# A change to a kernel

A Trainium2 kernel in raw Bass. Each change is traced through the code before it is run; then its result is given, and at the end why.

## The inputs

From the reference program:

~~~python
kernel_name = 'mk_early_fusion_embed_d1_tok_img1024_r4_af8871'
~~~

The reference program's inputs, by name, type and shape:

~~~text
x: float32 [32, 96, 96, 3]
x_txt: int32 [32, 32]
L0_tok_W_proj: float32 [256, 768]
L0_tok_b_proj: float32 [256]
L0_tok_pos_emb: float32 [36, 256]
L0_txt_weights: float32 [1026, 256]
L0_attn_W_x: float32 [512, 256]
L0_attn_b_x: float32 [512]
L0_attn_W_g: float32 [512, 256]
L0_attn_b_g: float32 [512]
L0_attn_conv_w: float32 [512, 1, 3]
L0_attn_conv_b: float32 [512]
L0_attn_A_raw: float32 [512, 16]
L0_attn_B_ssm: float32 [512, 16]
L0_attn_C_ssm: float32 [512, 16]
L0_attn_W_dt: float32 [512, 256]
L0_attn_b_dt: float32 [512]
L0_attn_W_out: float32 [256, 512]
L0_attn_b_out: float32 [256]
L0_attn_ln_g: float32 [256]
L0_attn_ln_b: float32 [256]
L0_ffn_router_w: float32 [4, 256]
L0_ffn_rn_g: float32 [256]
L0_ffn_rn_b: float32 [256]
L0_ffn_w1: float32 [4, 256, 512]
L0_ffn_ln_g: float32 [4, 512]
L0_ffn_ln_b: float32 [4, 512]
L0_ffn_w2: float32 [4, 512, 256]
L0_ffn_on_g: float32 [256]
L0_ffn_on_b: float32 [256]
~~~

## The kernel

This version passes the check below. Parts that the changes do not touch are left out, as marked.

~~~python
from contextlib import ExitStack
import concourse.bass as bass
from concourse import mybir
F32 = mybir.dt.float32
F32R = mybir.dt.float32r
I32 = mybir.dt.int32
U32 = mybir.dt.uint32
ALU = mybir.AluOpType
ACT = mybir.ActivationFunctionType
AX = mybir.AxisListType.X
P = 128
def build_kernel(nc, ins, out):
    B, IMG, _, CH = ins["x"].shape
    LT = ins["x_txt"].shape[1]
    D, PD = ins["L0_tok_W_proj"].shape
    PS = 16
    HP = IMG // PS
    LI = HP * HP
    L = LI + LT
    H, S = ins["L0_attn_A_raw"].shape
    E, _, HF = ins["L0_ffn_w1"].shape
    N = L * B
    NT = N // P
    TPT = P // B
    EARLY, LATEST = range(0, 2), range(15, NT)
    PARTS = [range(2, 9), range(9, 15)]
    NTI = LI // TPT
    DC, HC = D // P, H // P
    EPS = 1e-5
    BLOCKS = [(n, min(512, N - n)) for n in range(0, N, 512)]
    NB = len(BLOCKS)
    GB = B // 2
    ROWS = GB * HP
    CK = PD // P
    KT = CK // 2
    PWC = PS * CH
    NH0 = NT - NTI
    QN, QH = 16, H // HC // 16
    QC = QH * HC
    NBLK = [(2 * P * len(t) + E * (P - 1)) // P for t in PARTS]
    FIRST = [0, NBLK[0]]
    STRIDE = [len(t) + 1 for t in PARTS]
    NONE = [E * n for n in STRIDE]
    NK = sum(NBLK)
    TAB = (max(NBLK) + 3) // 4 * 4
    DEEP = 8
    FILL = 11
    FILLS = sum((n + FILL) // FILL for n in NONE)
    DX = D + 2
    LR = (L + 15) // 16 * 16
    stack = ExitStack()
    with stack:
        def sb(name, shape, dt=F32):
            return stack.enter_context(nc.sbuf_tensor(name, shape, dt))
        sems = {}
        def sem(name):
            if name not in sems:
                sems[name] = stack.enter_context(nc.semaphore(name))
            return sems[name]
        ident = sb("ident", [P, P])
        vec = sb("vec", [P, 52])
# ... lines 62 to 122 left out
        base = (nc.sbuf_base + 63) // 64 * 64
        def at(name, shape, offset, dt=F32):
            return nc.alloc_sbuf_tensor_at(name, shape, dt, offset=offset)
        def size(*shape):
            n = 4
            for s in shape:
                n *= s
            return (n + 63) // 64 * 64
        def place(start, end, *wanted):
            got = []
            for name, shape, *dt in wanted:
                got.append(at(name, shape, start, *dt))
                start += size(*shape[1:])
            assert start <= end, (wanted[-1][0], start, end)
            return got
# ... lines 138 to 144 left out
        TOP = nc.sbuf_usable_end
# ... lines 146 to 149 left out
        WT = place(R2, R3, *[(f"WT{w}_{v}", [P, DC, H], F32R) for w in ("dt", "x", "g") for v in ("hi", "lo")])
        WT = [WT[0:2], WT[2:4], WT[4:6]]
        AUX = R1 + size(NT, D) + size(NT, DX)
        assert AUX >= R2
        Wo, zjunk, rwt, w1_lo, w1_hi, w2, ong_b, onb_b, ysb, before, beats, ties, ranks, lastk, etab, rowr, toid, tally, sl0, sl1, sl = place(
            AUX, R4, ("Wo", [P, HC, D]), ("zjunk", [P, 2, D]), ("rwt", [E, D]), ("w1_lo", [P, E, DC, HF], F32R),
            ("w1_hi", [P, E, DC, HF], F32R), ("w2", [P, E, HC, D]), ("ong_b", [P, D]), ("onb_b", [P, D]), ("ysb", [P, 2, D]), ("before", [P, E, E]), ("beats", [P, 5, E, E]),
            ("ties", [P, 5, E, E]), ("ranks", [P, 5, E]), ("lastk", [P, 4, E]), ("etab", [1, 48], I32),
            ("rowr", [1, 48], I32), ("toid", [P, 8], U32), ("tally", [P, NT + 2, E]),
            ("sl0", [P, 5, E]), ("sl1", [P, 2, 5]), ("sl", [P, 2, 5, E]))
        RAW = AUX + size(HC, D) + size(2, D) + size(D)
        assert AUX + size(HC, D) + size(2, D) + size(D) <= R2 + 2 * size(DC, H) and RAW + size(E, DC, HF) <= R3
        w1raw = at("w1raw", [P, E, DC, HF], RAW)
        XI, pT_lo1, pT_hi, WpT_hi, WpT_lo, Wpr, Wr0, Wr1, Wr2 = place(
            R3, R5, ("XI", [ROWS, 2, HP, PD]), ("pT_lo1", [P, KT, LI, B], F32R), ("pT_hi", [P, CK, LI, B], F32R),
            ("WpT_hi", [P, CK, D], F32R), ("WpT_lo", [P, CK, D], F32R), ("Wpr", [P, DC, PD]), ("Wr0", [P, HC, D]),
            ("Wr1", [P, HC, D]), ("Wr2", [P, HC, D]))
# ... lines 167 to 170 left out
        posD, tabl, tabl_hi, tabl_lo = place(
            R2 + 4 * size(DC, H), R3, ("posD", [B, LT, B], F32R), ("tabl", [LT + 2, D]), ("tabl_hi", [P, D], F32R),
            ("tabl_lo", [P, D], F32R))
        spt, spj = place(R4, R5, ("spt", [P, 4, 512]), ("spj", [P, 2, 512]))
        yT, r1, h0r, xb, xg, bT_hi, bT_lo, hn = place(
            R4 + size(P, L), R5, ("yT", [P, 2, HC, P]),
            ("r1", [P, 4, D]), ("h0r", [P, 4, D]), ("xb", [P, 3, D]), ("xg", [P, 4, DX]), ("bT_hi", [P, 2, DC, P], F32R),
            ("bT_lo", [P, 2, DC, P], F32R), ("hn", [P, 2, HF]))
        got, acc = place(R4, R4 + size(P, L), ("got", [P, DEEP, 2, D]), ("acc", [P, DEEP, D]))
        OH, posb, posb_hi, posb_lo, sel, h0s, xs, tok, tf, zrow = place(
            R5, R6, ("OH", [P, LT * B], F32R), ("posb", [LI, D]), ("posb_hi", [P, D], F32R), ("posb_lo", [P, D], F32R),
            ("sel", [P, LI, B], F32R), ("h0s", [P, NH0, D]), ("xs", [P, 2, D]), ("tok", [B, LT], I32), ("tf", [B, 8, LT]),
            ("zrow", [QN, (L - 1) * QC // 4]))
# ... lines 184 to 188 left out
        TOEP = [0, 1, 2, 3, 0, 1, 2, 3, 0, 1, 2, 4, 5, 6, 7, 0]
# ... lines 190 to 207 left out
        h0d = nc.dram_tensor("h0_spill", [NT, P, D], F32).ap()
        xsd = [nc.dram_tensor(f"sorted_x{p}", [(NONE[p] + 1) * P, DX], F32).ap() for p in range(2)]
        yd = nc.dram_tensor("expert_y", [2 * N + NK * P, D], F32).ap()
        kpd = nc.dram_tensor("ssm_kernels", [QN, LR + L - 1, QC], F32).ap()
        bank = [stack.enter_context(nc.psum_tensor(f"bank{i}", [P, 512], F32)) for i in range(8)]
        x = ins["x"]
        img = x.rearrange("(g b) (hp py) w c -> g (b hp) py (w c)", g=2, py=PS)
        w_dram = [ins[n].rearrange("(c p) d -> p c d", p=P) for n in ("L0_attn_W_dt", "L0_attn_W_x", "L0_attn_W_g")]
        def rows(name):
            a = ins[name]
            while len(a.shape) > 1:
                a = a.rearrange("a b -> (a b)")
            return a.rearrange("(r p) -> r p", p=P)
        def vecs(name):
            first = 0
            for n in VECS:
                count = rows(n).shape[0]
                if n == name:
                    return first, count
                first += count
        VECS = ["L0_attn_b_x", "L0_attn_b_g", "L0_attn_b_dt", "L0_attn_conv_b", "L0_ffn_rn_g", "L0_ffn_rn_b",
                "L0_ffn_ln_g", "L0_ffn_ln_b"]
        NV = sum(rows(n).shape[0] for n in VECS)
        bx0, bg0, bdt0, cb0, rng0, rnb0, lng0, lnb0 = (vecs(n)[0] for n in VECS)
        state = lambda n: ins[n].rearrange("(c p) s -> p c s", p=P)
        TILE_ORDER = list(range(NTI, NT)) + list(range(NTI))
        BLOCK_ORDER = [3, 4, 0, 1, 2]
        H0_OUT = [(0, NH0), (NH0, NH0 + 3), (NH0 + 3, NH0 + 6), (NH0 + 6, NT)]
        def ready_tiles(nb):
            t0, t1 = BLOCKS[nb][0] // P, (BLOCKS[nb][0] + BLOCKS[nb][1]) // P
            return 1 + max(TILE_ORDER.index(t) for t in range(t0, t1))
        PREP = [("pos", 0), ("pos", 1), ("vec",)] + [("wp", c) for c in range(0, CK, 2)]
        IMAGES = [("img", half, g, wp) for g in range(2) for wp in range(HP) for half in range(2)]
        WEIGHTS = [("w", w, dc) for w in range(3) for dc in range(DC)]
        A_RING = PREP + IMAGES + WEIGHTS
        LAST_IMAGES = (len(PREP) + len(IMAGES) - 2, len(PREP) + len(IMAGES) - 1)
        A_STEPS = [("ring", q) for q in range(len(PREP))]
        ahead = list(range(len(PREP), len(A_RING)))
        for k in range(NT + 3):
            A_STEPS += [(f"a{s + 1}", TILE_ORDER[k - s]) for s in (3, 2, 1, 0) if 0 <= k - s < NT]
            count = 3 if k < NH0 else 1
            A_STEPS += [("ring", q) for q in ahead[:count]]
            ahead = ahead[count:]
            if k in (NT, NT + 1):
                A_STEPS.append(("dt", k - NT))
        assert not ahead
        FB = [list(range(i, min(i + 2, NT))) for i in range(0, NT, 2)]
# ... lines 255 to 258 left out
        TOKENS = [range(0, PARTS[1].start), range(PARTS[1].start, NT)]
        dense_of = lambda t: t if t < len(EARLY) else len(EARLY) + t - LATEST.start
        BLK = ([("early", t, e) for t in EARLY for e in range(E)] + [("sorted", k) for k in range(NK)]
# ... lines 262 to 272 left out
        def before_in(bank_of, i):
            return max((n for n in range(i) if bank_of(n) == bank_of(i)), default=-1)
# ... lines 275 to 279 left out
        RG = [range(0, 4), range(4, 9), range(9, 13), range(13, NT)]
# ... lines 281 to 283 left out
        BY_TILE = ["h0in", "yT", "xb", "h0b", "out", "x2T", "lgm", "gat", "fin"]
        BY_GROUP = ["lg", "sel", "rank"]
        BY_PART = ["table", "rel", "wts"]
        BLOCKWISE = ["load", "b1", "b2", "rs", "b3", "b4", "regs"]
        NAMES = {
# ... lines 289 to 294 left out
        STEPS = {
# ... lines 296 to 319 left out
        def there(who, kind, i):
            if kind in ("load", "regs") or (who == "pool" and kind in ("b1", "b4")):
                return BLK[i][0] == "sorted" and (kind != "regs" or (sort_of(i) - FIRST[block_part(sort_of(i))]) % 8 == 0)
            if kind == "b1":
                return new_rows(i) and (who != "pe" or BLK[i][0] != "early")
            if kind in ("scat", "gat"):
                return PARTS[0].start <= i < PARTS[1].stop
            return True
        def instances(who, kind):
            count = len(BLK) if kind in BLOCKWISE else NT if kind in BY_TILE + ["scat"] else len(RG) if kind in BY_GROUP else E if kind == "w1s" else 2 if kind in BY_PART else len(FB)
            return iter([i for i in range(count) if there(who, kind, i)])
        def order(who):
            left = {kind: instances(who, kind) for kind in NAMES[who].values()}
            return [(NAMES[who][step], next(left[NAMES[who][step]])) for step in STEPS[who]]
        CONSTS_AT = 8
        AHEAD = 4
        SV = 2 * QN // HC
# ... lines 337 to 339 left out
        def woven(j, nbs):
            v0 = SV * (j - 2)
            return [s for nb in nbs for s in proj(j, [nb]) + ssm(v0 + min(2 * nb, SV), v0 + min(2 * nb + 2, SV))]
        LATE = 2 * SV
        C_STEPS = (proj(1, range(NB)) + turns(0) + [("kT",)] + proj(2, range(NB)) + ssm(0, 4) + turns(1)
# ... lines 345 to 348 left out
        C_RING = [s for s in C_STEPS if s[0] not in ("proj", "ssm")]
        quads = lambda a: a.rearrange("p (m q) -> p q m", q=HC)
        def reached(nb, lag):
            n0, w = BLOCKS[nb]
            return max(0, n0 - lag * B), (N if nb == NB - 1 else n0 + w - lag * B)
        def c_reader(q):
            kind = C_RING[q][0]
            turn = kind == "uT" and (C_RING[q][1] < HC - 1 or C_RING[q][2] % 2 == 0)
            return "act" if kind == "wo" or turn else "dve"
        def y_reader(v):
            return "dve" if v >= LATE and v % 2 else "act"
        def y_read(v):
            who = y_reader(v)
            return who, sum(y_reader(k) == who for k in range(v + 1))
        def c_read(q):
            who = c_reader(q)
            return who, sum(c_reader(k) == who for k in range(q + 1))
        def gathered(t):
            return [k for k in range(PARTS[0].start, PARTS[1].stop) if k % DEEP == t % DEEP]
        def store(eng, i):
            if aside(i):
                eng.wait_ge(sem("result_pool"), sum(1 for t in range(i + 1) if aside(t)))
            else:
                eng.wait_ge(sem("result"), sum(1 for t in range(i + 1) if not aside(t)))
            eng.dma_start(out[:, TPT * i:TPT * (i + 1), :].rearrange("b t d -> t b d"), acc[:, i % DEEP, :]).then_inc(
                sem(f"out_stored{i % DEEP}"), 16)
        def h0_out(eng):
            for n in range(len(H0_OUT)):
                eng.wait_ge(sem(f"h0_stored{n}"), 32 if n == len(H0_OUT) - 1 else 16)
        def split3(pe, out_ap, a_hi, a_lo, b_hi, b_lo, start, stop):
            pe.matmul(out_ap, a_hi, b_hi, start=start, stop=False)
            pe.matmul(out_ap, a_hi, b_lo, start=False, stop=False)
            return pe.matmul(out_ap, a_lo, b_hi, start=False, stop=stop)
        def copy_b(act, o, i, bias):
            return act.activation(o, i, ACT.Identity, bias=bias)
        def log1p(act, q):
            w = BLOCKS[BLOCK_ORDER[q // HC]][1]
            act.wait_ge(sem("dt_exp"), q + 1)
            act.activation(spt[:, q % 4, 0:w], spt[:, q % 4, 0:w], ACT.Ln, bias=onec[:]).then_inc(sem("dt_ln"), 1)
        def patches(ps):
            return ps[:, 0:KT * ROWS].rearrange("p (k b hp) -> p k hp b", k=KT, hp=HP)
        def patches_hi(half, g, wp):
            return pT_hi[:].rearrange("p c (hp wp) b -> p c hp wp b", wp=HP)[
                :, half * KT:(half + 1) * KT, :, wp, g * GB:(g + 1) * GB]
        def lo_chunk(c):
            return pT_lo[0][:, c, 0:LI * B] if c < KT else pT_lo1[:, c - KT].rearrange("p t b -> p (t b)")
        def patches_lo(half, g, wp):
            a = pT_lo[0][:, 0:KT, 0:LI * B] if half == 0 else pT_lo1[:].rearrange("p c t b -> p c (t b)")
            return a.rearrange("p c (hp wp b) -> p c hp wp b", hp=HP, wp=HP)[:, :, :, wp, g * GB:(g + 1) * GB]
        def turned(eng, step, who):
            q = C_RING.index(step)
            if c_reader(q) != who:
                return
            _, j, k = step
            eng.wait_ge(sem("c_ps"), q + 1)
            if j >= 2:
                eng.wait_ge(sem("ssm_mm"), SV * (j - 1))
            dst = U2[:, j % 2, :, 4 * k:4 * k + 4]
            src = bank[4 + q % 2][0:L, :].rearrange("p (b h) -> p h b", b=4)
            ins_ = (eng.activation(dst, src, ACT.Identity) if who == "act" else eng.tensor_copy(dst, src))
            ins_.then_inc(sem(f"c_read_{who}"), 1)
        def rows_bank(i):
            return router_bank(group_of(BLK[i][1])) if BLK[i][0] == "early" else bank[0]
        def spread(a, w):
            return a.rearrange("p (t o) -> p t o", o=1).broadcast_to([P, w, E])
        block = stack.enter_context(nc.Block())
        @block.sync
        def _(sp):
            sp.dma_start(tok[:], ins["x_txt"]).then_inc(sem("tok_in"), 16)
            at_row = 0
            for n in VECS:
                a = rows(n)
                sp.dma_start(vec_rows[at_row:at_row + a.shape[0], :], a).then_inc(sem("vecs_in"), 16)
                at_row += a.shape[0]
            sp.dma_start(tabl[:], ins["L0_txt_weights"][0:LT + 2, :]).then_inc(sem("table_in"), 16)
            for g in range(2):
                for wp in range(HP):
                    sp.dma_start(XI[:, g, wp].rearrange("p (y k) -> p y k", k=PWC),
                                 img[g][:, :, wp * PWC:(wp + 1) * PWC]).then_inc(sem(f"img_in{g}{wp // 2}"), 16)
            for w in range(3):
                sp.dma_start(Wr[w][:], w_dram[w]).then_inc(sem(f"w_in{w}"), 16)
            for n, (m0, m1) in enumerate(H0_OUT):
                sp.wait_ge(sem("h0_copied"), m1)
                t0 = TILE_ORDER[m0]
                if m0 % NH0 + m1 - m0 <= NH0:
                    sp.dma_start(h0d[t0:t0 + m1 - m0].rearrange("t p d -> p t d"),
                                 h0s[:, m0 % NH0:m0 % NH0 + m1 - m0, :]).then_inc(sem(f"h0_stored{n}"), 16)
                else:
                    cut = NH0 - m0 % NH0
                    sp.dma_start(h0d[t0:t0 + cut].rearrange("t p d -> p t d"),
                                 h0s[:, m0 % NH0:, :]).then_inc(sem(f"h0_stored{n}"), 16)
                    sp.dma_start(h0d[t0 + cut:t0 + m1 - m0].rearrange("t p d -> p t d"),
                                 h0s[:, 0:m1 - m0 - cut, :]).then_inc(sem(f"h0_stored{n}"), 16)
                if n == 0:
                    for k in range(2):
                        sp.dma_start(bcs[:, k], state(("L0_attn_B_ssm", "L0_attn_C_ssm")[k])).then_inc(sem("small_in"), 16)
                    sp.dma_start(cw[:], ins["L0_attn_conv_w"].rearrange("(c p) o k -> p c (o k)", p=P)).then_inc(sem("small_in"), 16)
                    for t, name in ((lng_b, "L0_attn_ln_g"), (lnb_b, "L0_attn_ln_b")):
                        sp.dma_start(t[:], ins[name].partition_broadcast(P)).then_inc(sem("small_in"), 16)
                    sp.wait_ge(sem("consts"), 6)
                    for k in range(4):
# ... lines 450 to 453 left out
            for p in range(2):
                for n0 in range(0, NONE[p] + 1, FILL):
                    n = min(FILL, NONE[p] + 1 - n0)
                    sp.dma_start(xsd[p][n0 * P:(n0 + n) * P, :].rearrange("(n q) d -> q n d", q=P),
                                 zpad[:].rearrange("q (o d) -> q o d", o=1).broadcast_to([P, n, DX])).then_inc(
                                     sem("xs_zeroed"), 16)
            sp.wait_ge(sem("kt_ready"), 2)
# ... lines 461 to 464 left out
            for q in range(QN):
# ... lines 466 to 473 left out
                if q == 3:
                    sp.wait_ge(sem("dt_mm"), HC * NB)
                    sp.wait_ge(sem("small_in"), 80)
                    sp.dma_start(rwt[:], ins["L0_ffn_router_w"]).then_inc(sem("small_in"), 16)
                    sp.wait_ge(sem("xs_zeroed"), 16 * FILLS)
                    for c in range(DC):
                        sp.dma_start(Wor[c][:], ins["L0_attn_W_out"][c * P:(c + 1) * P, :]).then_inc(sem("small_in"), 16)
                    for n in range(2):
                        sp.dma_start(bo[n:n + 1, :], ins["L0_attn_b_out"].rearrange("(o d) -> o d", o=1)).then_inc(sem("small_in"), 16)
            for e in range(E):
                sp.dma_start(w1raw[:, e], ins["L0_ffn_w1"][e].rearrange("(c p) h -> p c h", p=P)).then_inc(
                    sem("experts_in"), 16)
            h0_out(sp)
            sp.wait_ge(sem("ssm_mm"), 2 * QN)
            for kind, i in order("sp"):
                if kind == "h0in":
                    if i >= 4:
                        sp.wait_ge(sem("h1"), i - 3)
                    sp.dma_start(h0r[:, i % 4, :], h0d[i]).then_inc(sem(f"h0_back{i % 4}"), 16)
                    if i == 3:
                        for t, name in ((ong_b, "L0_ffn_on_g"), (onb_b, "L0_ffn_on_b")):
                            sp.dma_start(t[:], ins[name].partition_broadcast(P)).then_inc(sem("w2_in"), 16)
                        sp.dma_start(w2[:], ins["L0_ffn_w2"].rearrange("e (c p) d -> p e c d", p=P)).then_inc(sem("w2_in"), 16)
                elif kind == "load":
                    m = sort_of(i)
# ... lines 499 to 524 left out
        def _(pool):
            pool.memset(busy[:].bitcast(F32), 1.0).then_inc(sem("busy"), 1)
            pool.memset(ident[:], 0.0).then_inc(sem("ident"), 1)
            pool.wait_ge(sem("ident"), 1)
            pool.affine_select(out=ident[:], in_=ident[:], compare_op=ALU.not_equal, fill=1.0, base=0,
                               pattern=[[-1, P]], channel_multiplier=1).then_inc(sem("ident"), 1)
            pool.iota(rowid[:], pattern=[[0, 1]], base=0, channel_multiplier=1,
                      allow_small_or_imprecise_dtypes=True).then_inc(sem("consts"), 1)
# ... lines 533 to 538 left out
            pool.memset(epsc[:], EPS).then_inc(sem("consts"), 1)
            pool.memset(onec[:], 1.0).then_inc(sem("consts"), 1)
            pool.iota(kio[:], pattern=[[-1, L]], base=L - 1, channel_multiplier=0,
                      allow_small_or_imprecise_dtypes=True).then_inc(sem("consts"), 1)
            for t in (OH, tabl_hi, tabl_lo, sel, posb_hi, posb_lo):
                pool.memset(t[:].bitcast(F32), 0.0).then_inc(sem("rows_zeroed"), 1)
            for p in range(2):
                pool.iota(ebase[:, p, :], pattern=[[STRIDE[p] * P, E]], base=0, channel_multiplier=0,
                          allow_small_or_imprecise_dtypes=True).then_inc(sem("sort_consts"), 1)
            pool.iota(eids[:], pattern=[[1, E]], base=1, channel_multiplier=0,
                      allow_small_or_imprecise_dtypes=True).then_inc(sem("sort_consts"), 1)
            pool.memset(onem[:], 1.0).then_inc(sem("sort_consts"), 1)
            pool.memset(tri[:], 1.0).then_inc(sem("sort_consts"), 1)
# ... lines 552 to 554 left out
            pool.affine_select(out=tri[:], in_=tri[:], compare_op=ALU.is_gt, fill=0.0, base=0, pattern=[[1, P]],
                               channel_multiplier=-1).then_inc(sem("sort_consts"), 1)
            pool.affine_select(out=mA[:], in_=mA[:], compare_op=ALU.is_ge, fill=0.0, base=0, pattern=[[0, 1]],
                               channel_multiplier=-1).then_inc(sem("sort_consts"), 1)
            pool.affine_select(out=mB[:], in_=mB[:], compare_op=ALU.is_ge, fill=1.0, base=0, pattern=[[0, 1]],
                               channel_multiplier=-1).then_inc(sem("sort_consts"), 1)
            linked = [0]
            def link(ins_):
                linked[0] += 1
                ins_.then_inc(sem("pool_link"), 1)
                pool.wait_ge(sem("pool_link"), linked[0])
            def mark(ins_):
                linked[0] += 1
                ins_.then_inc(sem("pool_link"), 1)
# ... lines 569 to 576 left out
            pool.affine_select(out=before[:], in_=before[:], compare_op=ALU.is_gt, fill=0.0, base=0,
                                    pattern=[[1, E], [-1, E]], channel_multiplier=0).then_inc(sem("block_consts"), 1)
            for p in range(2):
                pool.iota(tally[:, PARTS[p].start + p, :], pattern=[[STRIDE[p] * P, E]], base=0, channel_multiplier=0,
# ... lines 581 to 650 left out
        def _(pe):
            def project_dt(q):
# ... lines 653 to 665 left out
                mm.then_inc(sem("dt_mm"), 1)
            def warm(ps, count):
                for _ in range(count):
                    pe.matmul(ps[:], busy[:, 0:P], busy[:], start=True, stop=True)
            pe.wait_ge(sem("busy"), 1)
            warm(bank[0], 16)
            pe.wait_ge(sem("ident"), 2)
            for step in A_STEPS:
                if step[0] == "ring":
                    q = step[1]
                    kind, *rest = A_RING[q]
                    if q >= 4:
                        pe.wait_ge(sem("a_read"), q - 3)
                    ps = bank[q % 4]
                    if kind == "wp":
                        warm(ps, 2)
                    elif kind == "img":
                        warm(ps, 1)
                    if kind == "vec":
                        pe.wait_ge(sem("vecs_in"), 16 * len(VECS))
                        mm = pe.transpose(ps[:, 0:NV], vec_rows[0:NV, :], ident[0:NV, 0:NV])
                    elif kind == "pos":
                        pe.wait_ge(sem("posb"), 2)
                        k = rest[0]
                        mm = pe.matmul(ps[0:LT + 2, :], ones_b[:, 0:LT + 2],
# ... lines 691 to 699 left out
                        w, dc = rest
                        pe.wait_ge(sem(f"w_in{w}"), 16)
                        for j in range(HC):
                            mm = pe.transpose(ps[:, j * P:(j + 1) * P], Wr[w][:, j, dc * P:(dc + 1) * P], ident[:])
                    else:
                        half, g, wp = rest
                        pe.wait_ge(sem(f"img_in{g}{wp // 2}"), 32)
                        for kk in range(KT):
                            c0 = (half * KT + kk) * P
                            mm = pe.transpose(ps[:, kk * ROWS:(kk + 1) * ROWS], XI[:, g, wp, c0:c0 + P],
                                              ident[0:ROWS, 0:ROWS])
                    mm.then_inc(sem("a_ps"), 1)
                elif step[0] == "a1":
                    i = step[1]
                    m = TILE_ORDER.index(i)
                    ps = bank[4 + m % 2][:, 0:D]
                    if m >= 2:
                        pe.wait_ge(sem("h0_copied"), m - 1)
                    if i >= NTI:
                        pe.wait_ge(sem("posb"), 9)
                        pe.wait_ge(sem("posb"), 7)
                        at_i = OH[:, (i - NTI) * P:(i - NTI + 1) * P]
                        pe.matmul(ps, at_i, tabl_hi[:], start=True, stop=False)
                        mm = pe.matmul(ps, at_i, tabl_lo[:], start=False, stop=True)
                    else:
                        pe.wait_ge(sem("posb"), 5)
                        pe.wait_ge(sem("a_read"), len(PREP) + len(IMAGES))
                        for c in range(CK):
                            split3(pe, ps, pT_hi[:, c, TPT * i:TPT * (i + 1), :].rearrange("p t b -> p (t b)"),
                                   lo_chunk(c)[:, i * P:(i + 1) * P], WpT_hi[:, c, :], WpT_lo[:, c, :], c == 0, False)
                        at_i = sel[:, TPT * i:TPT * (i + 1), :].rearrange("p t b -> p (t b)")
                        pe.matmul(ps, at_i, posb_hi[:], start=False, stop=False)
                        mm = pe.matmul(ps, at_i, posb_lo[:], start=False, stop=True)
# ... lines 733 to 757 left out
            for q in range(2, AHEAD):
                project_dt(q)
            pe.wait_ge(sem("a_read"), len(A_RING))
            for nb in range(NB):
                pe.wait_ge(sem("xT"), ready_tiles(nb))
                project(0, nb)
            def idle(ps, count):
                for _ in range(count):
                    pe.matmul(ps[:], WT[0][0][:, 0, 0:P], WT[0][0][:, 0, :], start=True, stop=True)
# ... lines 767 to 838 left out
            def fill(ps, count):
                for _ in range(count):
                    pe.matmul(ps[:], w1_hi[:, 0, 0, 0:P], w1_hi[:, 0, 0, :], start=True, stop=True)
            expert = {}
            def of_expert(i, w, c):
                if BLK[i][0] == "sorted":
                    return w[:, bass.ds(expert[sort_of(i)], 1), c, :].rearrange("p o n -> p (o n)")
                return w[:, BLK[i][2], c, :]
# ... lines 847 to 962 left out
        def _(act):
            act.dma_start(Wpr[:], ins["L0_tok_W_proj"].rearrange("(c p) d -> p c d", p=P)).then_inc(sem("wp_in"), 16)
            act.dma_start(araw[:], state("L0_attn_A_raw")).then_inc(sem("araw_in"), 16)
            act.dma_start(posb[:], ins["L0_tok_pos_emb"]).then_inc(sem("pos_in"), 16)
            act.dma_start(bpb[:], ins["L0_tok_b_proj"].partition_broadcast(LI)).then_inc(sem("pos_in"), 16)
            def copy(o, i):
                return act.activation(o, i, ACT.Identity)
# ... lines 970 to 975 left out
            for step in A_STEPS:
# ... lines 977 to 993 left out
                    continue
                kind, m = step[0], TILE_ORDER.index(step[1])
                i = step[1]
                if kind == "a1":
                    act.wait_ge(sem("h0_ps"), m + 1)
                    if m >= NH0:
                        act.wait_ge(sem(f"h0_stored{(m - NH0) // NH0}"), 16)
                        act.wait_ge(sem("x"), m - NH0 + 1)
                    copy(h0s[:, m % NH0, :], bank[4 + m % 2][:, 0:D]).then_inc(sem("h0_copied"), 1)
                elif kind == "a3":
                    act.wait_ge(sem("mv0"), m + 1)
                    act.activation(sd0[:, i:i + 1], mv0[:, i, 1:2], ACT.Sqrt, bias=epsc[:]).then_inc(sem("sd0"), 1)
                elif kind == "a4":
# ... lines 1007 to 1009 left out
            def u_parts(j, nb):
                n0, w = BLOCKS[nb]
                c = j * NB + nb
                act.wait_ge(sem("u_mm"), c + 1)
                if j >= 2:
                    act.wait_ge(sem("mixed"), NB * (j - 1))
                copy_b(act, ur[:, j % 2, B + n0:B + n0 + w], bank[c % 2][:, 0:w], vec[:, bx0 + j:bx0 + j + 1])
                if j >= 2:
                    act.wait_ge(sem("c_ps"), 1 + max(q for q, s in enumerate(C_RING) if s[0:2] == ("uT", j - 2)))
                act.activation(hb[:, j % 2, n0:n0 + w], bank[c % 2][:, 0:w], ACT.Identity, scale=ncw[:, j, 1:2],
                               bias=vb[:, j:j + 1]).then_inc(sem("v_init"), 1)
            def gate(j, nb):
                n0, w = BLOCKS[nb]
                c = j * NB + nb
                act.wait_ge(sem("g_mm"), c + 1)
                act.activation(gb[j % 2][:, n0:n0 + w], bank[2 + c % 2][:, 0:w], ACT.Sigmoid, bias=nbg[:, j:j + 1],
                               scale=-1.0).then_inc(sem("gate"), 1)
            def time_steps(first, end):
                act.preload_act_table_set("natural_log_exp_and_others")
                for q in range(first, end):
                    w = BLOCKS[BLOCK_ORDER[q // HC]][1]
                    act.wait_ge(sem("dt_capped"), q + 1)
                    act.activation(spt[:, q % 4, 0:w], spt[:, q % 4, 0:w], ACT.Exp).then_inc(sem("dt_exp"), 1)
                    if q > first:
                        log1p(act, q - 1)
                log1p(act, end - 1)
            time_steps(0, AHEAD)
            act.wait_ge(sem("a_ps"), len(A_RING))
            act.wait_ge(sem("conv_consts"), 6)
            for nb in range(NB):
# ... lines 1040 to 1180 left out
        def _(dve):
            linked = [0]
            def link(ins_):
                linked[0] += 1
                ins_.then_inc(sem("dve_link"), 1)
                dve.wait_ge(sem("dve_link"), linked[0])
            def mark(ins_):
                linked[0] += 1
                ins_.then_inc(sem("dve_link"), 1)
                return linked[0]
            def need(n):
                dve.wait_ge(sem("dve_link"), n)
            def signal(ins_, name, n):
                ins_.then_inc(sem(name), 1)
                dve.wait_ge(sem(name), n)
# ... lines 1196 to 1205 left out
            link(dve.tensor_scalar(tf[:, 5, :], tf[:, 6, :], 1.0, None, ALU.add))
            dve.wait_ge(sem("ident"), 2)
            dve.tensor_tensor(posD[:], tf[:, 5, :].rearrange("p (j o) -> p j o", o=1).broadcast_to([B, LT, B]),
                              ident[0:B, 0:B].rearrange("p (o b) -> p o b", o=1).broadcast_to([B, LT, B]),
                              ALU.mult).then_inc(sem("posb"), 1)
            dve.memset(ones_b[:].bitcast(F32), 1.0).then_inc(sem("posb"), 1)
            dve.wait_ge(sem("araw_in"), 16)
            dve.tensor_scalar(atmp[:], araw[:], 40.0, None, ALU.min).then_inc(sem("a_capped"), 1)
            dve.wait_ge(sem("rows_zeroed"), 6)
            dve.tensor_copy(sel[0:LI], ident[0:LI, 0:LI].rearrange("p (t o) -> p t o", o=1).broadcast_to([LI, LI, B])
                            ).then_inc(sem("posb"), 1)
            dve.wait_ge(sem("pos_in"), 32)
            link(dve.tensor_tensor(posb[:], posb[:], bpb[:], ALU.add))
            signal(dve.tensor_copy(posb_hi[0:LI], posb[:]), "posb", 4)
            dve.tensor_tensor(posb_lo[0:LI], posb[:], posb_hi[0:LI].bitcast(F32), ALU.subtract).then_inc(sem("posb"), 1)
            dve.wait_ge(sem("table_in"), 16)
            signal(dve.tensor_copy(tabl_hi[0:LT + 2], tabl[:]), "posb", 6)
            dve.tensor_tensor(tabl_lo[0:LT + 2], tabl[:], tabl_hi[0:LT + 2].bitcast(F32), ALU.subtract).then_inc(sem("posb"), 1)
            for step in A_STEPS:
                if step[0] == "ring":
                    q = step[1]
                    kind, *rest = A_RING[q]
                    ps = bank[q % 4]
                    dve.wait_ge(sem("a_ps"), q + 1)
                    if kind == "vec":
                        dve.tensor_copy(vec[:, 0:NV], ps[:, 0:NV]).then_inc(sem("a_read"), 1)
                    elif kind == "wp":
                        c = rest[0]
                        dve.wait_ge(sem("wp_hi"), c // 2 + 1)
                        dve.tensor_tensor(WpT_lo[:, c:c + 2, :].rearrange("p c e -> p (c e)"), ps[:],
                                          WpT_hi[:, c:c + 2, :].rearrange("p c e -> p (c e)").bitcast(F32),
                                          ALU.subtract).then_inc(sem("a_read"), 1)
                    elif kind == "pos":
                        k = rest[0]
                        dve.wait_ge(sem("consts"), 6)
                        signal(dve.tensor_scalar(OH[0:LT + 2, k * 512:(k + 1) * 512], ps[0:LT + 2, :], rowid[0:LT + 2, :], None,
                                                 ALU.is_equal), "posb", 8 + k)
                        dve.sem_inc(sem("a_read"), 1)
                    elif kind == "w":
                        w, dc = rest
                        dve.wait_ge(sem("w_hi"), w * DC + dc + 1)
                        dve.tensor_tensor(WT[w][1][:, dc, :], ps[:], WT[w][0][:, dc, :].bitcast(F32), ALU.subtract
                                          ).then_inc(sem("a_read"), 1)
                    else:
                        half, g, wp = rest
                        dve.wait_ge(sem("img_hi"), q - len(PREP) + 1)
                        dve.tensor_tensor(
                            patches_lo(half, g, wp), patches(ps), patches_hi(half, g, wp).bitcast(F32),
# ... lines 1254 to 1275 left out
            dve.wait_ge(sem("xT_ps"), NT)
            dve.wait_ge(sem("a_ps"), len(A_RING))
            dve.wait_ge(sem("x"), NT)
            dve.scalar_tensor_tensor(nmr0[:], mv0[:, :, 0], -1.0, rs0[:], ALU.mult, ALU.mult).then_inc(sem("conv_consts"), 1)
            dve.wait_ge(sem("small_in"), 80)
            dve.tensor_scalar(nbg[:], vec[:, bg0:bg0 + HC], -1.0, None, ALU.mult).then_inc(sem("conv_consts"), 1)
            link(dve.tensor_scalar(ncw[:], cw[:], -1.0, None, ALU.mult))
            link(dve.tensor_scalar(ncw[:, :, 1], cw[:, :, 1], -1.0, 1.0, ALU.mult, ALU.add))
# ... lines 1284 to 1288 left out
            def convolve(j, nb):
                c, (a, b) = j * NB + nb, reached(nb, 1)
                dve.wait_ge(sem("v_init"), c + 1)
                dve.wait_ge(sem("gate"), c + 1)
                u, v = ur[:, j % 2], hb[:, j % 2, a:b]
                link(dve.scalar_tensor_tensor(v, u[:, a:b], ncw[:, j, 0:1], v, ALU.mult, ALU.add))
                link(dve.scalar_tensor_tensor(v, u[:, 2 * B + a:2 * B + b], ncw[:, j, 2:3], v, ALU.mult, ALU.add))
                link(dve.tensor_tensor(v, v, gb[j % 2][:, a:b], ALU.mult))
                dve.tensor_tensor(v, u[:, B + a:B + b], v, ALU.subtract).then_inc(sem("mixed"), 1)
            def capped(q):
                w, j = BLOCKS[BLOCK_ORDER[q // HC]][1], q % HC
                dve.wait_ge(sem("dt_mm"), q + 1)
                dve.tensor_scalar(spt[:, q % 4, 0:w], bank[4 + q % 4][:, 0:w], vec[:, bdt0 + j:bdt0 + j + 1], 40.0,
                                  ALU.add, ALU.min).then_inc(sem("dt_capped"), 1)
            def taken(k):
                w, j = BLOCKS[BLOCK_ORDER[k // HC]][1], k % HC
                dve.wait_ge(sem("dt_ln"), k + 1)
                if k >= 2:
                    dve.wait_ge(sem("dt_read"), k - 1)
                dve.scalar_tensor_tensor(spj[:, k % 2, 0:w], bank[4 + k % 4][:, 0:w], vec[:, bdt0 + j:bdt0 + j + 1],
                                         spt[:, k % 4, 0:w], ALU.add, ALU.max,
                                         accum_out=dts[:, j, k // HC:k // HC + 1]).then_inc(sem("dt_read"), 1)
# ... lines 1311 to 1344 left out
            def kernel_sum(j):
                if j == 0:
                    dve.wait_ge(sem("a_exp"), 3)
                    link(dve.scalar_tensor_tensor(wmix[:], wmix[:], 1.0, winv[:], ALU.subtract, ALU.mult))
                    link(dve.tensor_tensor(wmix[:], wmix[:], bcs[:, 0], ALU.mult))
                    link(dve.tensor_tensor(wmix[:], wmix[:], bcs[:, 1], ALU.mult))
                dve.wait_ge(sem("powers"), j + 1)
                link(dve.tensor_tensor(Eb[:, j], Eb[:, j], wmix[:, j].rearrange("p (o s) -> p o s", o=1).broadcast_to([P, L, S]),
                                       ALU.mult))
                dve.reduce_sum(Kk[:, j, :], Eb[:, j], AX).then_inc(sem("kernel_sum"), 1)
# ... lines 1355 to 1632 left out
def kernel(**inputs):
# ... lines 1634 to 1637 left out
    arrays, ins = {}, {}
    for name, value in inputs.items():
        a = _np.ascontiguousarray(value)
        arrays[f"in_{name}_dram"] = a
        ins[name] = nc.dram_tensor(f"in_{name}_dram", a.shape, mybir.dt.from_np(a.dtype), kind="ExternalInput").ap()
    batch, seq = inputs["x"].shape[0], 36 + inputs["x_txt"].shape[1]
    out = nc.dram_tensor("out_0_dram", (batch, seq, inputs["L0_tok_W_proj"].shape[0]), F32, kind="ExternalOutput").ap()
# ... lines 1645 to 1648 left out
~~~

## The check

Each version is built for the chip and then run in the instruction-level simulator with its race detector on. The run must end, and the outputs must be finite and agree with the reference within bounds. A version can fail by a data race, a semaphore race, a deadlock, NaN or inf, wrong values, a read of memory that it has not written, or a refusal by the build. The simulator fills memory that was never written with NaN and refuses most reads of bytes that still belong to an earlier tile. The race detector takes semaphore waits and drains, with what follows from them, as order. Queue order serves between TensorE's matmuls and transposes, except in the row-tile case below; on another engine it does not order a compute instruction's write after an earlier compute instruction's read, whatever the distance. It also counts as data races, when nothing orders them, two engines on one PSUM bank and 32-partition quadrant, reads included; two matmuls from different row tiles of one tiling mode into one bank and quadrant; and two Pool instructions in which different Q7 cores both read or both write the same 16 partitions, the cores being counted from each operand's start partition. A wait on an engine's compute instruction covers its earlier compute instructions. Most reads of SBUF or PSUM bytes last written under another tensor's name are refused, padding included.

## Change 1, to the kernel above

~~~diff
--- before.py
+++ after.py
@@ -230,22 +230,22 @@
         NV = sum(rows(n).shape[0] for n in VECS)
         bx0, bg0, bdt0, cb0, rng0, rnb0, lng0, lnb0 = (vecs(n)[0] for n in VECS)
         state = lambda n: ins[n].rearrange("(c p) s -> p c s", p=P)
-        TILE_ORDER = list(range(NTI, NT)) + list(range(NTI))
-        BLOCK_ORDER = [3, 4, 0, 1, 2]
+        TILE_ORDER = [9, 10, 8, 11, 0, 12, 1, 13, 2, 14, 3, 15, 4, 16, 5, 6, 7]
+        BLOCK_ORDER = [2, 0, 3, 4, 1]
         H0_OUT = [(0, NH0), (NH0, NH0 + 3), (NH0 + 3, NH0 + 6), (NH0 + 6, NT)]
         def ready_tiles(nb):
             t0, t1 = BLOCKS[nb][0] // P, (BLOCKS[nb][0] + BLOCKS[nb][1]) // P
             return 1 + max(TILE_ORDER.index(t) for t in range(t0, t1))
-        PREP = [("pos", 0), ("pos", 1), ("vec",)] + [("wp", c) for c in range(0, CK, 2)]
+        PREP = [("pos", 0), ("pos", 1)] + [("wp", c) for c in range(0, CK, 2)]
         IMAGES = [("img", half, g, wp) for g in range(2) for wp in range(HP) for half in range(2)]
         WEIGHTS = [("w", w, dc) for w in range(3) for dc in range(DC)]
-        A_RING = PREP + IMAGES + WEIGHTS
-        LAST_IMAGES = (len(PREP) + len(IMAGES) - 2, len(PREP) + len(IMAGES) - 1)
-        A_STEPS = [("ring", q) for q in range(len(PREP))]
-        ahead = list(range(len(PREP), len(A_RING)))
+        A_RING = PREP + IMAGES + [("vec",)] + WEIGHTS
+        FIRST_IMAGES = 12
+        A_STEPS = [("ring", q) for q in range(len(PREP) + FIRST_IMAGES)]
+        ahead = list(range(len(PREP) + FIRST_IMAGES, len(A_RING)))
         for k in range(NT + 3):
             A_STEPS += [(f"a{s + 1}", TILE_ORDER[k - s]) for s in (3, 2, 1, 0) if 0 <= k - s < NT]
-            count = 3 if k < NH0 else 1
+            count = 6 if k < 2 else 1
             A_STEPS += [("ring", q) for q in ahead[:count]]
             ahead = ahead[count:]
             if k in (NT, NT + 1):
@@ -415,21 +415,21 @@
         @block.sync
         def _(sp):
             sp.dma_start(tok[:], ins["x_txt"]).then_inc(sem("tok_in"), 16)
+            sp.dma_start(tabl[:], ins["L0_txt_weights"][0:LT + 2, :]).then_inc(sem("table_in"), 16)
+            for g in range(2):
+                for wp in range(HP):
+                    sp.dma_start(XI[:, g, wp].rearrange("p (y k) -> p y k", k=PWC),
+                                 img[g][:, :, wp * PWC:(wp + 1) * PWC]).then_inc(sem(f"img_in{g}{wp // 2}"), 16)
             at_row = 0
             for n in VECS:
                 a = rows(n)
                 sp.dma_start(vec_rows[at_row:at_row + a.shape[0], :], a).then_inc(sem("vecs_in"), 16)
                 at_row += a.shape[0]
-            sp.dma_start(tabl[:], ins["L0_txt_weights"][0:LT + 2, :]).then_inc(sem("table_in"), 16)
-            for g in range(2):
-                for wp in range(HP):
-                    sp.dma_start(XI[:, g, wp].rearrange("p (y k) -> p y k", k=PWC),
-                                 img[g][:, :, wp * PWC:(wp + 1) * PWC]).then_inc(sem(f"img_in{g}{wp // 2}"), 16)
             for w in range(3):
                 sp.dma_start(Wr[w][:], w_dram[w]).then_inc(sem(f"w_in{w}"), 16)
             for n, (m0, m1) in enumerate(H0_OUT):
                 sp.wait_ge(sem("h0_copied"), m1)
-                t0 = TILE_ORDER[m0]
+                t0 = m0
                 if m0 % NH0 + m1 - m0 <= NH0:
                     sp.dma_start(h0d[t0:t0 + m1 - m0].rearrange("t p d -> p t d"),
                                  h0s[:, m0 % NH0:m0 % NH0 + m1 - m0, :]).then_inc(sem(f"h0_stored{n}"), 16)
@@ -489,7 +489,7 @@
                 if kind == "h0in":
                     if i >= 4:
                         sp.wait_ge(sem("h1"), i - 3)
-                    sp.dma_start(h0r[:, i % 4, :], h0d[i]).then_inc(sem(f"h0_back{i % 4}"), 16)
+                    sp.dma_start(h0r[:, i % 4, :], h0d[TILE_ORDER.index(i)]).then_inc(sem(f"h0_back{i % 4}"), 16)
                     if i == 3:
                         for t, name in ((ong_b, "L0_ffn_on_g"), (onb_b, "L0_ffn_on_b")):
                             sp.dma_start(t[:], ins[name].partition_broadcast(P)).then_inc(sem("w2_in"), 16)
@@ -542,6 +542,9 @@
                       allow_small_or_imprecise_dtypes=True).then_inc(sem("consts"), 1)
             for t in (OH, tabl_hi, tabl_lo, sel, posb_hi, posb_lo):
                 pool.memset(t[:].bitcast(F32), 0.0).then_inc(sem("rows_zeroed"), 1)
+            pool.wait_ge(sem("rows_zeroed"), 6)
+            pool.affine_select(out=sel[:], in_=sel[:].bitcast(F32), compare_op=ALU.not_equal, fill=1.0, base=0,
+                               pattern=[[-1, LI], [0, B]], channel_multiplier=1).then_inc(sem("rows_zeroed"), 1)
             for p in range(2):
                 pool.iota(ebase[:, p, :], pattern=[[STRIDE[p] * P, E]], base=0, channel_multiplier=0,
                           allow_small_or_imprecise_dtypes=True).then_inc(sem("sort_consts"), 1)
@@ -679,8 +682,6 @@
                     ps = bank[q % 4]
                     if kind == "wp":
                         warm(ps, 2)
-                    elif kind == "img":
-                        warm(ps, 1)
                     if kind == "vec":
                         pe.wait_ge(sem("vecs_in"), 16 * len(VECS))
                         mm = pe.transpose(ps[:, 0:NV], vec_rows[0:NV, :], ident[0:NV, 0:NV])
@@ -723,6 +724,7 @@
                         mm = pe.matmul(ps, at_i, tabl_lo[:], start=False, stop=True)
                     else:
                         pe.wait_ge(sem("posb"), 5)
+                        pe.wait_ge(sem("rows_zeroed"), 7)
                         pe.wait_ge(sem("a_read"), len(PREP) + len(IMAGES))
                         for c in range(CK):
                             split3(pe, ps, pT_hi[:, c, TPT * i:TPT * (i + 1), :].rearrange("p t b -> p (t b)"),
@@ -1212,8 +1214,7 @@
             dve.wait_ge(sem("araw_in"), 16)
             dve.tensor_scalar(atmp[:], araw[:], 40.0, None, ALU.min).then_inc(sem("a_capped"), 1)
             dve.wait_ge(sem("rows_zeroed"), 6)
-            dve.tensor_copy(sel[0:LI], ident[0:LI, 0:LI].rearrange("p (t o) -> p t o", o=1).broadcast_to([LI, LI, B])
-                            ).then_inc(sem("posb"), 1)
+            dve.sem_inc(sem("posb"), 1)
             dve.wait_ge(sem("pos_in"), 32)
             link(dve.tensor_tensor(posb[:], posb[:], bpb[:], ALU.add))
             signal(dve.tensor_copy(posb_hi[0:LI], posb[:]), "posb", 4)
~~~

### Trace

1. The diff, hunk by hunk.
 - Schedule: new `TILE_ORDER` and `BLOCK_ORDER`; `vec` moves from `PREP` to just after `IMAGES` in `A_RING`; `LAST_IMAGES` goes; 12 images are issued up front, then 6, 6, 1, 1, ... Touches banks 0-3, `a_read`, `a_ps`, and every consumer of the order.
 - SP: the `vec_rows` loads move behind `tabl` and `XI`; `h0d` is stored by position (`t0 = m0`).
 - SP `h0in`: reads `h0d[TILE_ORDER.index(i)]`.
 - Pool: waits for `rows_zeroed` 6, then an `affine_select` writes `sel` and raises it to 7.
 - PE: no `warm` before images; the image `a1` also waits for `rows_zeroed` 7.
 - DVE: the copy into `sel` becomes `dve.sem_inc(sem("posb"), 1)`.

2. Shapes. The kernel call uses `seq = 36 + ...`, so LI = 36 and HP = 6. `LATEST = range(15, NT)` and the listed order give NT = 17. Two `pos` chunks of 512 columns cover LT*B = 1024. With 36*B + 1024 = 2176, B = 32 and LT = 32, so TPT = 4, NTI = 9, NH0 = 8. `ROWS` is 96; PD = 768 gives CK = 6 and KT = 3. A `wp` step fills one bank with two chunks, so D = 256 and DC = 2. The `w` transposes put HC*128 columns in a bank, consistent with HC = 4 and H = 512.

3. The order itself. All 17 tiles appear once. `ready_tiles` gives block 0: 11, block 1: 17, block 2: 4, block 3: 12, block 4: 14. `[2, 0, 3, 4, 1]` follows 4, 11, 12, 14, 17.

4. Does the spill still match? Position m uses slot m % 8. Store 0 covers m 0-7; store 1 covers 8-10 from slots 0-2; store 2 covers 11-13 from slots 3-5. Store 3 has 6 + 3 = 9 > 8, so cut = 2: `h0d[14:16]` from slots 6-7 and `h0d[16:17]` from slot 0. Tile i was written at its position, which `h0d[TILE_ORDER.index(i)]` reads. ACT's reuse at m = 16 waits for `h0_stored1`, which covers position 8. This closes.

5. Ring counts. `PREP` has 5 entries, images are q = 5..28, `vec` is 29, weights are 30..35; the total stays 36. The preface issues q = 0..16; k = 0 issues 17-22, k = 1 issues 23-28, k = 2 issues 29. The weights then go at k = 3 (30), 4 (31), 5 (32), 6 (33), 7 (34) and 8 (35). The first image `a1`, tile 8 at k = 2, waits for `a_read` 29, exactly q = 0..28, all earlier on PE. `img_hi` uses `q - len(PREP) + 1`, which is 1 at q = 5. Bank reuse is held by `a_read >= q - 3`. No cycle appears. Whether left-out lines use `LAST_IMAGES`, or a literal `a_read` count in `project_dt` (left out), cannot be read here.

6. `sel`. The value of the pattern is p - t, constant over b. Where it differs from 0 the stored 0 is kept; where p = t, 1.0 is filled. Partitions 36-127 stay zero. Pool waits for its own six memsets first, and PE waits for 7. The operands are SBUF, which Pool may access. This closes.

7. `posb`. Is the third increment still ordered behind the second? The lines are `dve.memset(ones_b[:]...).then_inc(sem("posb"), 1)`, then a wait on `araw_in`, a `tensor_scalar`, a wait on Pool's memsets, and the bare `sem_inc`. PE waits for `posb` 2 before reading `ones_b`. The Trainium skill's PSUM page says semaphore ops run on the sequencer, which waits only for dispatch of earlier instructions, not for completion. So `posb` could reach 2 from `posD` plus the bare increment. Elsewhere the kernel puts `signal(...)`, with its wait, before `dve.sem_inc(sem("a_read"), 1)`. This remains a possible semaphore race. In time, the wait for six Pool memsets normally lets the small memset finish, and whether the detector models the increment as separate is not shown.

8. Moved weight steps: whose bytes do they overwrite? WT is placed from R2 in the order dt hi, dt lo, x hi, x lo, g hi, g lo, each size(DC, H) = 2*512*4 = 4096 bytes. `posD, tabl, tabl_hi, tabl_lo` start at `R2 + 4 * size(DC, H)`. Relative to that point: `posD` 0-4096, `tabl` 4096-5120, `tabl_hi` 5120-6144, `tabl_lo` 6144-7168. WT g hi is 0-4096 and WT g lo 4096-8192. Thus `WT[2][1][:, 0, :]` (4096-6144) covers `tabl` and `tabl_hi`, and `WT[2][1][:, 1, :]` (6144-8192) covers `tabl_lo`.

9. When are these written? q = 34 is ("w", 2, 0) at the end of k = 7, and q = 35 is ("w", 2, 1) at the end of k = 8. DVE writes `WT[w][1][:, dc, :]`. Text tiles read the table in `pe.matmul(ps, at_i, tabl_hi[:], start=True, stop=False)` and in the `tabl_lo` matmul. In the new order text tiles 9, 10, 11, 12, 13, 14, 15, 16 sit at k = 0, 1, 3, 5, 7, 9, 11, 13. Tile 13 at k = 7 precedes ring 34 on PE, and DVE waits for `a_ps` 35, so that read is safe. Tiles 14, 15 and 16 come after the overwrite. Before the change the text tiles were k = 0..7 and the g weights came at k = 12 and 13, so the overlay was sound.

10. Could a wait keep the overwrite behind tile 16? DVE's `w` step waits for `a_ps` and `w_hi` only. `a_ps` 35 comes from PE at k = 7, before tile 14's matmul. DVE's A_STEPS also reach q = 34 before their k = 9 steps. Nothing rewrites the table afterwards.

11. Is the conflict an unordered pair or an ordered bad read? At k = 9 PE first meets the later stages of positions 6 to 8. The printed chain from statistics through ACT's `sd0` in stage a3 suggests that normalised `x` of position 6 needs DVE work at k = 8 or 9, after q = 34, and PE's transpose would inherit that order. The exact lines are left out. On that reading, tile 14's `tabl_hi` read is ordered after the write and finds bytes last written under a WT tensor's name. If the chain does not reach DVE that late, the same pair is a data race.

12. Remaining places. `posD` is read only by the `pos` rings, long before g hi is written. The moved `vec_rows` loads keep their `vecs_in` wait, and `vec` is still written before the weights on DVE. Dropping `warm` removes only scratch writes to the bank.

13. Weighing. The overlay fault is present on every schedule: `tabl_hi` and `tabl_lo` are destroyed at k = 7 and 8 with three text tiles still to be computed. The likely first report is the refused read of `tabl_hi` at position 9; a data race on the same bytes is next. The bare `posb` increment is an earlier but only possible semaphore race. The forecast is failure by reading another tensor's bytes.

Verdict before the run: it reads memory that it has not written, or goes out of bounds (chance of passing: 4 in 100).

### Result

The version failed with a semaphore race.

~~~text
SemaphoreRace: PE (I-1556) waits for semaphore $187 posb >= 2, which can be met by DVE (I-7512) (incremented it to 1), DVE (I-7513) (incremented it to 2) and also by DVE (I-7512) (incremented it to 1), DVE (I-7517) (incremented it to 3): on hardware the wait may pass after either.
~~~

## Trying a fix

Step 7 found this: DVE I-7512 and I-7513 are posD and the ones_b memset, I-7517 the bare sem_inc, able to satisfy PE's posb >= 2 before the memset ends. DVE must wait for 2 first. Steps 8 to 10's table overwrite is mended too, holding the g weights past tile 16.

~~~diff
--- before.py
+++ after.py
@@ -246,5 +246,5 @@
         for k in range(NT + 3):
             A_STEPS += [(f"a{s + 1}", TILE_ORDER[k - s]) for s in (3, 2, 1, 0) if 0 <= k - s < NT]
-            count = 6 if k < 2 else 1
+            count = 6 if k < 2 else 0 if 7 <= k < TILE_ORDER.index(NT - 1) else 1
             A_STEPS += [("ring", q) for q in ahead[:count]]
             ahead = ahead[count:]
@@ -1211,5 +1211,5 @@
                               ident[0:B, 0:B].rearrange("p (o b) -> p o b", o=1).broadcast_to([B, LT, B]),
                               ALU.mult).then_inc(sem("posb"), 1)
-            dve.memset(ones_b[:].bitcast(F32), 1.0).then_inc(sem("posb"), 1)
+            signal(dve.memset(ones_b[:].bitcast(F32), 1.0), "posb", 2)
             dve.wait_ge(sem("araw_in"), 16)
             dve.tensor_scalar(atmp[:], araw[:], 40.0, None, ALU.min).then_inc(sem("a_capped"), 1)
~~~

The sem_inc now follows a wait for both counted increments, so PE's posb >= 2 cannot pass without the memset; the total stays 9. Ring entries 34 and 35 move to k = 13 and 14, after tile 16's table matmuls, and their a_ps waits order the overwrites. All 36 entries are still issued before the dt steps. The risk left is a left-out wait or overlay that assumes text tiles first; passing is more likely than not. Chance of passing: 77 in 100.

The patched version passed the check.

The run confirms that the two hunks together pass; neither was tested alone, and the patched version was not run on a chip. The `signal` line cures the reported race, because the bare increment now follows DVE's wait for the memset. The other hunk issues no ring entry at k = 7 to 12, so the last two weight entries now come after the `a1` steps of tiles 14, 15 and 16 instead of before them. No run reported the overlay it mends.

## Why change 1 failed

The rule that decides the case is in the Trainium skill's PSUM page: sequencer instructions wait only until earlier ones are dispatched, so a trailing increment is no completion signal, while one attached to an engine instruction is. Before change 1 the third increment belonged to the `sel` copy, an engine instruction behind the memset on DVE's strict FIFO. By that page a chip is exposed too: PE could read unwritten `ones_b`, though the wait for Pool's memsets probably makes the window rare (not run).

The trace in hindsight. Step 7 found the pair and the rule, but left them as "a possible semaphore race" and set against them that "the wait for six Pool memsets normally lets the small memset finish". That may hold for the timing, but it is no order. The contrast that the step itself quoted decides the case: the passing `dve.sem_inc(sem("a_read"), 1)` follows `signal`, which waits for the instruction's own increment, and nothing waited for the memset.

Step 13 then ranked this as "an earlier but only possible semaphore race". The check takes semaphore waits and drains, with what follows from them, as order, not likely timing, so likely timing could not clear the pair, and PE meets this wait before any `a1`.

The overlay in steps 8 to 10 recounts correctly: q = 34 and 35 fall at k = 7 and 8, with text tiles at k = 9, 11 and 13. The patched version moves them to k = 13 and 14, behind tile 16's matmuls. The failing run did not report the overlay, and no run had it with the race gone, so step 11's choice between a refusal and a data race remains untested.

To carry over. When an engine instruction that carries a semaphore increment is replaced by a bare sequencer increment, check, for each lower wait on that semaphore, that the bare increment is ordered after the completion of the increments that the wait counts (by a wait or a drain), or after the lower wait itself; with neither, the wait can be met by the wrong set.
